# DLRM tower in raw Bass: start-up split between two engines, PE warm-up, two-stage replication of the CIN operand, reordered auxiliary-bank work, and column-packed third-layer sums

A Trainium2 kernel in raw Bass, reviewed for correctness before it was run.

## The reference

~~~python
import numpy as np
import jax
import jax.numpy as jnp
def _softmax(x, axis=-1):
    return jax.nn.softmax(x, axis=axis)
def _gelu(x):
    return jax.nn.gelu(x, approximate=True)
def _silu(x):
    return jax.nn.silu(x)
def _sigmoid(x):
    return jax.nn.sigmoid(x)
def _layernorm(x, axis=-1, eps=1e-05):
    m = jnp.mean(x, axis=axis, keepdims=True)
    v = jnp.var(x, axis=axis, keepdims=True)
    return (x - m) / jnp.sqrt(v + eps)
def _scatter_add(tgt, idx, src, axis=0):
    return tgt.at[idx].add(src)
def _segment_sum(src, seg, n):
    return jax.ops.segment_sum(src, seg, n)
kernel_name = 'mk_dlrm_tower_d1_rec_r8_7ca2cd'
def setup_inputs(seed: int=0):
    np.random.seed(seed)
    _w = jnp.asarray
    def _rec_inputs():
        import jax
        import jax.numpy as jnp
        _tk = jax.random.key(seed)
        dense_ctx = jax.random.normal(jax.random.fold_in(_tk, 190), (512, 16), jnp.float32)
        ids = jnp.stack([jax.random.randint(jax.random.fold_in(_tk, 200 + f), (512,), 0, v, jnp.int32) for f, v in enumerate([1000, 1000, 1000, 1000, 125000, 1250, 1000, 1000, 1250, 1250, 1000, 12500, 12500, 125000, 1000, 1000, 12500, 12500, 1000, 1000, 125000, 12500, 1250, 125000])], axis=1)
        tbl_0 = 0.05 * jax.random.normal(jax.random.fold_in(_tk, 500 + 0), (1000, 16), jnp.float32)
        tbl_1 = 0.05 * jax.random.normal(jax.random.fold_in(_tk, 500 + 1), (1000, 16), jnp.float32)
        tbl_2 = 0.05 * jax.random.normal(jax.random.fold_in(_tk, 500 + 2), (1000, 16), jnp.float32)
        tbl_3 = 0.05 * jax.random.normal(jax.random.fold_in(_tk, 500 + 3), (1000, 16), jnp.float32)
        tbl_4 = 0.05 * jax.random.normal(jax.random.fold_in(_tk, 500 + 4), (125000, 16), jnp.float32)
        tbl_5 = 0.05 * jax.random.normal(jax.random.fold_in(_tk, 500 + 5), (1250, 16), jnp.float32)
        tbl_6 = 0.05 * jax.random.normal(jax.random.fold_in(_tk, 500 + 6), (1000, 16), jnp.float32)
        tbl_7 = 0.05 * jax.random.normal(jax.random.fold_in(_tk, 500 + 7), (1000, 16), jnp.float32)
        tbl_8 = 0.05 * jax.random.normal(jax.random.fold_in(_tk, 500 + 8), (1250, 16), jnp.float32)
        tbl_9 = 0.05 * jax.random.normal(jax.random.fold_in(_tk, 500 + 9), (1250, 16), jnp.float32)
        tbl_10 = 0.05 * jax.random.normal(jax.random.fold_in(_tk, 500 + 10), (1000, 16), jnp.float32)
        tbl_11 = 0.05 * jax.random.normal(jax.random.fold_in(_tk, 500 + 11), (12500, 16), jnp.float32)
        tbl_12 = 0.05 * jax.random.normal(jax.random.fold_in(_tk, 500 + 12), (12500, 16), jnp.float32)
        tbl_13 = 0.05 * jax.random.normal(jax.random.fold_in(_tk, 500 + 13), (125000, 16), jnp.float32)
        tbl_14 = 0.05 * jax.random.normal(jax.random.fold_in(_tk, 500 + 14), (1000, 16), jnp.float32)
        tbl_15 = 0.05 * jax.random.normal(jax.random.fold_in(_tk, 500 + 15), (1000, 16), jnp.float32)
        tbl_16 = 0.05 * jax.random.normal(jax.random.fold_in(_tk, 500 + 16), (12500, 16), jnp.float32)
        tbl_17 = 0.05 * jax.random.normal(jax.random.fold_in(_tk, 500 + 17), (12500, 16), jnp.float32)
        tbl_18 = 0.05 * jax.random.normal(jax.random.fold_in(_tk, 500 + 18), (1000, 16), jnp.float32)
        tbl_19 = 0.05 * jax.random.normal(jax.random.fold_in(_tk, 500 + 19), (1000, 16), jnp.float32)
        tbl_20 = 0.05 * jax.random.normal(jax.random.fold_in(_tk, 500 + 20), (125000, 16), jnp.float32)
        tbl_21 = 0.05 * jax.random.normal(jax.random.fold_in(_tk, 500 + 21), (12500, 16), jnp.float32)
        tbl_22 = 0.05 * jax.random.normal(jax.random.fold_in(_tk, 500 + 22), (1250, 16), jnp.float32)
        tbl_23 = 0.05 * jax.random.normal(jax.random.fold_in(_tk, 500 + 23), (125000, 16), jnp.float32)
        _rk = jax.random.fold_in(_tk, 7)
        W_top1 = 0.0693375 * jax.random.normal(jax.random.fold_in(_tk, 801), (208, 512), jnp.float32)
        W_top2 = 0.0441942 * jax.random.normal(jax.random.fold_in(_tk, 802), (512, 256), jnp.float32)
        W_top3 = 0.0625 * jax.random.normal(jax.random.fold_in(_tk, 803), (256, 1), jnp.float32)
        b_top1 = jnp.zeros((512,), jnp.float32)
        b_top2 = jnp.zeros((256,), jnp.float32)
        return (dense_ctx, ids, tbl_0, tbl_1, tbl_2, tbl_3, tbl_4, tbl_5, tbl_6, tbl_7, tbl_8, tbl_9, tbl_10, tbl_11, tbl_12, tbl_13, tbl_14, tbl_15, tbl_16, tbl_17, tbl_18, tbl_19, tbl_20, tbl_21, tbl_22, tbl_23, W_top1, b_top1, W_top2, b_top2, W_top3)
    dense_ctx, ids, tbl_0, tbl_1, tbl_2, tbl_3, tbl_4, tbl_5, tbl_6, tbl_7, tbl_8, tbl_9, tbl_10, tbl_11, tbl_12, tbl_13, tbl_14, tbl_15, tbl_16, tbl_17, tbl_18, tbl_19, tbl_20, tbl_21, tbl_22, tbl_23, W_top1, b_top1, W_top2, b_top2, W_top3 = _rec_inputs()
    def _L0_rec_setup():
        import jax, jax.numpy as jnp
        import numpy as np
        B, F, D = (512, 24, 16)
        LAYER_SIZES = [64, 64, 64]
        def _cin_forward(X0, Ws):
            F_ = X0.shape[1]
            Xk = X0
            outs = []
            for W in Ws:
                H_prev = Xk.shape[1]
                Wr = W.reshape(F_, H_prev, W.shape[1])
                Xk = jnp.einsum('bfd,bhd,fho->bod', X0, Xk, Wr)
                outs.append(Xk.sum(axis=2))
            return jnp.concatenate(outs, axis=1)
        key = jax.random.key(seed)
        k0, k1, k2, k3 = jax.random.split(key, 4)
        X0 = jax.random.normal(k0, (B, F, D), dtype=jnp.float32)
        prev = F
        Ws = []
        for k, h in zip((k1, k2, k3), LAYER_SIZES):
            Ws.append(jax.random.normal(k, (prev * F, h), dtype=jnp.float32) * 0.01)
            prev = h
        return {'X0': X0, 'W0': Ws[0], 'W1': Ws[1], 'W2': Ws[2]}
    _L0_rec_all = _L0_rec_setup()
    _L0_rec_in = {k: v for k, v in _L0_rec_all.items() if k in ('W0', 'W1', 'W2')}
    del _L0_rec_all
    return {'dense_ctx': dense_ctx, 'ids': ids, 'tbl_0': tbl_0, 'tbl_1': tbl_1, 'tbl_2': tbl_2, 'tbl_3': tbl_3, 'tbl_4': tbl_4, 'tbl_5': tbl_5, 'tbl_6': tbl_6, 'tbl_7': tbl_7, 'tbl_8': tbl_8, 'tbl_9': tbl_9, 'tbl_10': tbl_10, 'tbl_11': tbl_11, 'tbl_12': tbl_12, 'tbl_13': tbl_13, 'tbl_14': tbl_14, 'tbl_15': tbl_15, 'tbl_16': tbl_16, 'tbl_17': tbl_17, 'tbl_18': tbl_18, 'tbl_19': tbl_19, 'tbl_20': tbl_20, 'tbl_21': tbl_21, 'tbl_22': tbl_22, 'tbl_23': tbl_23, 'W_top1': W_top1, 'b_top1': b_top1, 'W_top2': W_top2, 'b_top2': b_top2, 'W_top3': W_top3, 'L0_rec_W0': _L0_rec_in['W0'], 'L0_rec_W1': _L0_rec_in['W1'], 'L0_rec_W2': _L0_rec_in['W2']}
def reference(dense_ctx, ids, tbl_0, tbl_1, tbl_2, tbl_3, tbl_4, tbl_5, tbl_6, tbl_7, tbl_8, tbl_9, tbl_10, tbl_11, tbl_12, tbl_13, tbl_14, tbl_15, tbl_16, tbl_17, tbl_18, tbl_19, tbl_20, tbl_21, tbl_22, tbl_23, W_top1, b_top1, W_top2, b_top2, W_top3, L0_rec_W0, L0_rec_W1, L0_rec_W2):
    import jax
    import jax.numpy as jnp
    def _L0_rec_ref(X0, W0, W1, W2):
        import jax, jax.numpy as jnp
        import numpy as np
        B, F, D = (512, 24, 16)
        LAYER_SIZES = [64, 64, 64]
        def _cin_forward(X0, Ws):
            F_ = X0.shape[1]
            Xk = X0
            outs = []
            for W in Ws:
                H_prev = Xk.shape[1]
                Wr = W.reshape(F_, H_prev, W.shape[1])
                Xk = jnp.einsum('bfd,bhd,fho->bod', X0, Xk, Wr)
                outs.append(Xk.sum(axis=2))
            return jnp.concatenate(outs, axis=1)
        return _cin_forward(X0, (W0, W1, W2))
    e = jnp.stack([tbl_0[ids[:, 0]], tbl_1[ids[:, 1]], tbl_2[ids[:, 2]], tbl_3[ids[:, 3]], tbl_4[ids[:, 4]], tbl_5[ids[:, 5]], tbl_6[ids[:, 6]], tbl_7[ids[:, 7]], tbl_8[ids[:, 8]], tbl_9[ids[:, 9]], tbl_10[ids[:, 10]], tbl_11[ids[:, 11]], tbl_12[ids[:, 12]], tbl_13[ids[:, 13]], tbl_14[ids[:, 14]], tbl_15[ids[:, 15]], tbl_16[ids[:, 16]], tbl_17[ids[:, 17]], tbl_18[ids[:, 18]], tbl_19[ids[:, 19]], tbl_20[ids[:, 20]], tbl_21[ids[:, 21]], tbl_22[ids[:, 22]], tbl_23[ids[:, 23]]], axis=1)
    z = _L0_rec_ref(e, L0_rec_W0, L0_rec_W1, L0_rec_W2)
    z = z.reshape(z.shape[0], -1)
    h = jnp.concatenate([z, dense_ctx], axis=1)
    h = jnp.maximum(h @ W_top1 + b_top1, 0.0)
    h = jnp.maximum(h @ W_top2 + b_top2, 0.0)
    y = h @ W_top3
    return y
_drawn_inputs = setup_inputs
def setup_inputs(seed=0):
    import zlib
    import numpy as np
    out = dict(_drawn_inputs(seed))
    spreads = {'b_top1': (0.0, 0.1), 'b_top2': (0.0, 0.1)}
    factors = {'tbl_0': 8.0,
     'tbl_1': 8.0,
     'tbl_2': 8.0,
     'tbl_3': 8.0,
     'tbl_4': 8.0,
     'tbl_5': 8.0,
     'tbl_6': 8.0,
     'tbl_7': 8.0,
     'tbl_8': 8.0,
     'tbl_9': 8.0,
     'tbl_10': 8.0,
     'tbl_11': 8.0,
     'tbl_12': 8.0,
     'tbl_13': 8.0,
     'tbl_14': 8.0,
     'tbl_15': 8.0,
     'tbl_16': 8.0,
     'tbl_17': 8.0,
     'tbl_18': 8.0,
     'tbl_19': 8.0,
     'tbl_20': 8.0,
     'tbl_21': 8.0,
     'tbl_22': 8.0,
     'tbl_23': 8.0,
     'L0_rec_W0': 8.0,
     'L0_rec_W1': 8.0,
     'L0_rec_W2': 8.0}
    for name, (base, spread) in spreads.items():
        noise = np.random.default_rng([zlib.crc32(name.encode()), seed]).standard_normal(out[name].shape)
        drawn = base * np.exp(spread * noise) if base else spread * noise
        out[name] = jnp.asarray(drawn.astype(out[name].dtype))
    for name, factor in factors.items():
        out[name] = (out[name] * factor).astype(out[name].dtype)
    return out
~~~

## The kernel before

This version passed the check below.

~~~python
from contextlib import ExitStack
import numpy as np
import concourse.bass as bass
from concourse import mybir
B, F, D = 512, 24, 16
H = 64
PARTS = 3
XR = PARTS * F
TILES = B // 128
PAIRS = 2 * TILES
HB = 32
N = HB * D
LAST = TILES - 1
KD = F // 2 + 1
KC = 5
C1 = -(-KD // KC)
U2 = 8
V2 = 16
I2, J2 = F // U2, H // V2
QH = H // 32
GB = 8
GP = HB // GB
GC = (F + 1) * GB
M1, M2 = 512, 256
Q1, Q2 = M1 // 128, M2 // 128
def dlrm_tower(nc, ids, tables, dense_t, w0a, w0b, w1, w2, wt1, bt1, wt2, bt2, wt3,
               sel_a1, sel_b1, sel_x0, sel_n, eye_f, eye_b, mask, out):
    f32, bf16, i32 = mybir.dt.float32, mybir.dt.bfloat16, mybir.dt.int32
    ALU, ACT, AX = mybir.AluOpType, mybir.ActivationFunctionType, mybir.AxisListType
    L1_OPS, OPS = 3, 3 + 2 * I2
    SLOTS = [(0, 1), (2, 3), (0, 1), (2,), (3,), (0,), (1,), (2,), (3,)]
    def ops(p, idx):
        if isinstance(p, int) and p == -1:
            return idx + 1
        n = p * OPS + (idx + L1_OPS + 1)
        return n - L1_OPS if isinstance(p, int) and p == PAIRS - 1 else n
    def slot_free(p, idx):
        first, last = isinstance(p, int) and p <= 0, isinstance(p, int) and p == PAIRS - 1
        if idx in (0, 1):
            if first:
                return None if p == -1 else ops(-1, 2)
            return ops(p - 1, (6, 8)[idx])
        if idx == 2:
            return ops(p, 0)
        if idx in (3, 4):
            return ops(p - 1, 8) if last else ops(p, 1)
        if idx in (5, 6):
            return ops(p - 1, 6) if last else ops(p, 2)
        return ops(p, idx - 4)
    AUX6 = ["T1", "X0n_e", "X2T_e", "G1_e", "X0n_o", "X2T_o", "G1_o"]
    AUX7 = ["T0", "A1_e0", "A1_e1", "G0_e", "A1_o0", "A1_o1", "G0_o"]
    PRE6, PRE7 = 1, 5
    B_COPIES = 16 * 2 * U2
    def aux6(t, name):
        order = [x for x in AUX6 if x[0] != "T"] if isinstance(t, int) else AUX6
        return t * len(AUX6) + (PRE6 + order.index(name) + 1)
    def aux7(t, name):
        order = [x for x in AUX7 if x[0] == "G"] if isinstance(t, int) else AUX7
        return t * len(AUX7) + (PRE7 + order.index(name) + 1)
    with ExitStack() as ctx:
        def sb(name, shape, dt=f32):
            return ctx.enter_context(nc.sbuf_tensor(name, shape, dt))
        def psum(name, shape):
            return ctx.enter_context(nc.psum_tensor(name, shape, f32))
        def sem(name):
            return ctx.enter_context(nc.semaphore(name))
        ids_sb = sb("ids_sb", [128, TILES, F], i32)
        w0a_sb = sb("w0a_sb", [128, C1, H])
        w0b_sb = sb("w0b_sb", [128, C1, H])
        w0_sb = sb("w0_sb", [128, C1, H])
        w1_sb = sb("w1_sb", [128, I2, J2, H])
        w2_sb = sb("w2_sb", [128, F, H])
        wt1a_sb = sb("wt1a_sb", [128, M1])
        wt1b_sb = sb("wt1b_sb", [H + D, M1])
        wt2_sb = sb("wt2_sb", [128, Q1, M2])
        wt3_sb = sb("wt3_sb", [128, Q2])
        bt1_sb = sb("bt1_sb", [128, Q1])
        bt2_sb = sb("bt2_sb", [128, Q2])
        sel_a1_sb = sb("sel_a1_sb", [XR, 128], bf16)
        sel_b1_sb = sb("sel_b1_sb", [XR, C1, 128], bf16)
        sel_x0_sb = sb("sel_x0_sb", [XR, I2, 128], bf16)
        sel_n_sb = sb("sel_n_sb", [XR, F], bf16)
        eye_f_sb = sb("eye_f_sb", [128, 128])
        eye_b_sb = sb("eye_b_sb", [128, 128], bf16)
        mask_sb = sb("mask_sb", [128, GB])
        emb = sb("emb", [128, TILES, F, D])
        rest = sb("rest", [128, D, F])
        parts = sb("parts", [128, D, PARTS, F], bf16)
        x0t = sb("x0t", [XR, PAIRS * 2 * N], bf16)
        a1 = sb("a1", [128, 2, 2, N])
        z1a = sb("z1a", [128, 2, 2, N])
        z1b = sb("z1b", [128, 2, N])
        x1q = sb("x1q", [32, 2, QH, N])
        bx = sb("bx", [128, 2, 2, J2, N])
        z2 = sb("z2", [128, I2, 2, J2, N])
        x2_sb = sb("x2_sb", [128, N])
        x2t = sb("x2t", [128, GP, 128])
        bd = sb("bd", [128, 2 * GP, F + 1, GB])
        g_sb = sb("g_sb", [128, F + 1, PAIRS, HB])
        s1 = sb("s1", [128, PAIRS, HB])
        in_a = sb("in_a", [128, PAIRS, 2, HB])
        in_b = sb("in_b", [H + D, PAIRS, 2, HB])
        h1 = z2[:, 0, 0]
        h2 = z2[:, 0, 1, 0:Q2]
        y_sb = sb("y_sb", [1, B])
        ring = psum("ring", [128, 4, N])
        x1_ps = psum("x1_ps", [128, N])
        x2_ps = psum("x2_ps", [128, N])
        ps6 = psum("ps6", [128, N])
        ps7 = psum("ps7", [128, N])
        ids_in = sem("ids_in")
        consts_in = sem("consts_in")
        w0_in = sem("w0_in")
        w_in = sem("w_in")
        rows_landed = sem("rows_landed")
        split_step = sem("split_step")
        parts_ready = sem("parts_ready")
        w0_ready = sem("w0_ready")
        reps_ready = sem("reps_ready")
        z_ready = sem("z_ready")
        x1_done = sem("x1_done")
        l2_done = sem("l2_done")
        s1_ready = sem("s1_ready")
        b_copied = sem("b_copied")
        b_ready = sem("b_ready")
        aux6_full, aux6_free = sem("aux6_full"), sem("aux6_free")
        aux7_full, aux7_free = sem("aux7_full"), sem("aux7_free")
        x0t_ready = sem("x0t_ready")
        a1_ready = sem("a1_ready")
        bd_ready = sem("bd_ready")
        sum_cols = sem("sum_cols")
        x2_copied = sem("x2_copied")
        x2t_ready = sem("x2t_ready")
        g_ready = sem("g_ready")
        z3_done = sem("z3_done")
        in_ready_v, in_ready_a = sem("in_ready_v"), sem("in_ready_a")
        h1_done = sem("h1_done")
        h1_ready_v, h1_ready_a = sem("h1_ready_v"), sem("h1_ready_a")
        h2_done = sem("h2_done")
        h2_ready_v, h2_ready_a = sem("h2_ready_v"), sem("h2_ready_a")
        y_done, y_ready, y_out = sem("y_done"), sem("y_ready"), sem("y_out")
        block = ctx.enter_context(nc.Block())
        def split(builder, engine, e, t):
            hi, mid, lo = (parts[:, :, k, :] for k in range(PARTS))
            builder.tensor_copy(hi, e).then_inc(split_step, 1)
            engine.wait_ge(split_step, 3 * t + 1)
            builder.tensor_tensor(rest[:], e, hi, ALU.subtract).then_inc(split_step, 1)
            engine.wait_ge(split_step, 3 * t + 2)
            builder.tensor_copy(mid, rest[:]).then_inc(split_step, 1)
            engine.wait_ge(split_step, 3 * t + 3)
            builder.tensor_tensor(lo, rest[:], mid, ALU.subtract).then_inc(parts_ready, 1)
        @block.sync
        def _(sp):
            sp.dma_start(ids_sb[:], ids).then_inc(ids_in, 16)
            for dst, src in ((eye_b_sb, eye_b), (sel_a1_sb, sel_a1), (sel_b1_sb, sel_b1), (sel_x0_sb, sel_x0)):
                sp.dma_start(dst[:], src).then_inc(consts_in, 16)
            for dst, src in ((w0a_sb, w0a), (w0b_sb, w0b)):
                sp.dma_start(dst[:], src).then_inc(w0_in, 16)
            for dst, src in ((w1_sb[:], w1), (sel_n_sb[:], sel_n), (mask_sb[:], mask), (eye_f_sb[:], eye_f),
                             (w2_sb[0:H], w2), (w2_sb[H:2 * H], w2),
                             (wt1a_sb[:], wt1[0:128]), (wt1b_sb[:], wt1[128:2 * H + H + D]),
                             (wt2_sb[:], wt2), (wt3_sb[:], wt3), (bt1_sb[:], bt1), (bt2_sb[:], bt2),
                             (in_b[H:H + D].rearrange("p a s b -> p (a s b)"), dense_t)):
                sp.dma_start(dst, src).then_inc(w_in, 16)
            for p in range(PAIRS):
                if p:
                    sp.wait_ge(b_ready, B_COPIES * p)
                if p >= 2:
                    sp.wait_ge(z_ready, ops(p - 2, OPS - 1))
                sp.wait_ge(b_copied, p + 1)
                for half in range(2):
                    for u in range(U2):
                        sp.dma_start(bx[u * V2:(u + 1) * V2, p % 2, :, half::2], x1q[half * V2:(half + 1) * V2])\
                            .then_inc(b_ready, 16)
            sp.wait_ge(y_ready, 1)
            sp.dma_start(out, y_sb[:]).then_inc(y_out, 16)
            sp.wait_ge(y_out, 16)
        @block.gpsimd
        def _(pool):
            pool.wait_ge(ids_in, 16)
            for t in range(TILES):
                for f in range(F):
                    nc.gpsimd.indirect_dma_start(
                        out=emb[:, t, f, :], out_offset=None, in_=tables[f][:, :],
                        in_offset=bass.IndirectOffsetOnAxis(ap=ids_sb[:, t, f:f + 1], axis=0),
                    ).then_inc(rows_landed, 16)
                pool.wait_ge(rows_landed, 16 * F * (t + 1))
                if t:
                    pool.wait_ge(x0t_ready, 2 * t)
                    split(nc.gpsimd, pool, emb[:, t].rearrange("p f d -> p d f"), t)
        @block.vector
        def _(dve):
            def layer1(p, idx, q):
                if idx == 0:
                    if not (isinstance(p, int) and p == -1):
                        dve.wait_ge(x1_done, p + 1)
                    dve.wait_ge(a1_ready, p * 2 + 4)
                dve.wait_ge(reps_ready, ops(p, idx))
                b = SLOTS[idx][0]
                if idx < 2:
                    left = a1[:, q, idx].rearrange("p (a n) -> p a n", a=1).to_broadcast([128, 2, N])
                    nc.vector.tensor_tensor(z1a[:, idx], ring[:, b:b + 2], left, ALU.mult).then_inc(z_ready, 1)
                else:
                    nc.vector.tensor_tensor(z1b[:], ring[:, b:b + 2], a1[:, q], ALU.mult).then_inc(z_ready, 1)
            def layer2(p, i, s, q):
                if i == 0 and s == 0:
                    dve.wait_ge(b_ready, p * B_COPIES + B_COPIES)
                if s == 0 and not (isinstance(p, int) and p == 0):
                    dve.wait_ge(l2_done, p * I2 + (i + 1 - I2))
                idx = L1_OPS + 2 * i + s
                dve.wait_ge(reps_ready, ops(p, idx))
                b = SLOTS[idx][0]
                x0 = ring[:, b:b + 1].to_broadcast([128, J2, N])
                nc.vector.tensor_tensor(z2[:, i, s], x0, bx[:, q, s], ALU.mult).then_inc(z_ready, 1)
            def sum_x1(p):
                dve.wait_ge(b_copied, p + 1)
                at = s1[:, p] if isinstance(p, int) else s1[:, bass.ds(p, 1)].rearrange("p a b -> p (a b)")
                nc.vector.reduce_sum(at, x1_ps[:].rearrange("p (d b) -> p b d", b=HB), AX.X).then_inc(s1_ready, 1)
            def period(p, q, last=False):
                if not last:
                    for idx in range(L1_OPS):
                        layer1(p, idx, 1 - q)
                for i in range(I2):
                    for s in range(2):
                        layer2(p, i, s, q)
                    if i == 0 and not last:
                        sum_x1(p + 1)
            dve.wait_ge(w_in, 16 * 13)
            for q in range(2 * GP):
                last_col = nc.vector.tensor_copy(bd[:, q, F, :], mask_sb[:])
            last_col.then_inc(sum_cols, 1)
            dve.wait_ge(w0_in, 32)
            nc.vector.tensor_tensor(w0_sb[:], w0a_sb[:], w0b_sb[:], ALU.add).then_inc(w0_ready, 1)
            dve.wait_ge(rows_landed, 16 * F)
            split(nc.vector, dve, emb[:, 0].rearrange("p f d -> p d f"), 0)
            for idx in range(L1_OPS):
                layer1(-1, idx, 0)
            sum_x1(0)
            period(0, 0)
            with dve.Fori(0, LAST) as t:
                period(t * 2 + 1, 1)
                period(t * 2 + 2, 0)
            period(PAIRS - 1, 1, last=True)
            for s in range(2):
                nc.vector.tensor_copy(in_a[0:H, :, s, :], s1[s * H:(s + 1) * H])
            dve.wait_ge(g_ready, 2 * PAIRS)
            for s in range(2):
                cp = nc.vector.tensor_copy(in_a[H:2 * H, :, s, :], g_sb[s * H:(s + 1) * H, F])
            cp.then_inc(in_ready_v, 1)
            for q in range(1, Q1, 2):
                dve.wait_ge(h1_done, q + 1)
                nc.vector.tensor_scalar(h1[:, q], ring[:, q], bt1_sb[:, q:q + 1], 0.0,
                                        ALU.add, ALU.max).then_inc(h1_ready_v, 1)
            dve.wait_ge(h2_done, 2)
            nc.vector.tensor_scalar(h2[:, 1], x2_ps[:], bt2_sb[:, 1:2], 0.0, ALU.add, ALU.max)\
                .then_inc(h2_ready_v, 1)
            dve.wait_ge(y_done, 1)
            nc.vector.tensor_copy(y_sb[:], ps6[0:1, :]).then_inc(y_ready, 1)
        @block.tensor
        def _(pe):
            def cols(p, s):
                return x0t[:, p * (2 * N) + s * N:p * (2 * N) + (s + 1) * N] if isinstance(p, int) else \
                    x0t[:, bass.ds(p * (2 * N) + s * N, N)]
            def select(dst, sel, p, s):
                return nc.tensor.matmul(dst, sel, cols(p, s), start=True, stop=True)
            def reps(p, idx):
                free = slot_free(p, idx)
                if free is not None:
                    pe.wait_ge(z_ready, free)
                if idx < 2:
                    todo = [(sel_b1_sb[:, c], idx) for c in range(2)]
                elif idx == 2:
                    todo = [(sel_b1_sb[:, 2], s) for s in range(2)]
                else:
                    i, s = divmod(idx - L1_OPS, 2)
                    todo = [(sel_x0_sb[:, i], s)]
                for b, (sel, s) in zip(SLOTS[idx], todo):
                    mm = select(ring[:, b], sel, p + 1 if idx < L1_OPS else p, s)
                mm.then_inc(reps_ready, 1)
            def halves(acc, w, z, first, final):
                for s in range(2):
                    mm = nc.tensor.matmul(acc[s * H:(s + 1) * H, :], w, z(s), start=first, stop=final)
                return mm
            def main1(p, c):
                if c == 0:
                    pe.wait_ge(z_ready, ops(p, 1))
                    if not (isinstance(p, int) and p == -1):
                        pe.wait_ge(s1_ready, p + 1)
                if c == 2:
                    pe.wait_ge(z_ready, ops(p, 2))
                mm = halves(x1_ps, w0_sb[:, c], lambda s: z1b[:, s] if c == 2 else z1a[:, s, c], c == 0, c == 2)
                if c == 2:
                    mm.then_inc(x1_done, 1)
            def main2(p, i, j):
                if j == 0:
                    pe.wait_ge(z_ready, ops(p, L1_OPS + 2 * i + 1))
                    if i == 0 and not (isinstance(p, int) and p == 0):
                        pe.wait_ge(x2_copied, p * 1)
                mm = halves(x2_ps, w1_sb[:, i, j], lambda s: z2[:, i, s, j],
                            (i, j) == (0, 0), (i, j) == (I2 - 1, J2 - 1))
                if j == J2 - 1:
                    mm.then_inc(l2_done, 1)
            def transposes(tiles, part, count):
                bank, free = ((ps7, aux7_free), (ps6, aux6_free))[part]
                pe.wait_ge(parts_ready, tiles)
                if not (isinstance(count, int) and count == 1):
                    pe.wait_ge(free, count - 1)
                for d in range(8):
                    tp = nc.tensor.transpose(bank[:].bitcast(bf16)[0:XR, d * 128:(d + 1) * 128],
                                             parts[:, 8 * part + d].rearrange("p a f -> p (a f)"), eye_b_sb[:])
                tp.then_inc((aux7_full, aux6_full)[part], 1)
            def left_factor(p, s, count, tiles_in):
                pe.wait_ge(x0t_ready, tiles_in)
                pe.wait_ge(aux7_free, count - 1)
                select(ps7[:], sel_a1_sb[:], p, s).then_inc(aux7_full, 1)
            def x0_by_column(p, count):
                pe.wait_ge(aux6_free, count - 1)
                for s in range(2):
                    for g in range(GP):
                        by_group = x0t[:].rearrange("r (m g) -> r g m", g=GP)[:, g]
                        at = p * (2 * 128) + s * 128
                        c = by_group[:, at:at + 128] if isinstance(p, int) else by_group[:, bass.ds(at, 128)]
                        q = s * GP + g
                        mm = nc.tensor.matmul(ps6[:, q * F:(q + 1) * F], c, sel_n_sb[:], start=True, stop=True)
                mm.then_inc(aux6_full, 1)
            def x2_by_column(p, count):
                pe.wait_ge(x2_copied, p + 1)
                pe.wait_ge(aux6_free, count - 1)
                for g in range(GP):
                    c = x2_sb[:].rearrange("r (m g) -> r g m", g=GP)[:, g]
                    tp = nc.tensor.transpose(ps6[:, g * 128:(g + 1) * 128], c, eye_f_sb[:])
                tp.then_inc(aux6_full, 1)
            def outer_sums(p, count6, count7):
                pe.wait_ge(x2t_ready, p + 1)
                pe.wait_ge(bd_ready, p + 1)
                for g in range(GP):
                    if g == 0:
                        pe.wait_ge(aux7_free, count7 - 1)
                    if g == 2:
                        pe.wait_ge(aux6_free, count6 - 1)
                    bank = (ps7, ps6)[g // 2]
                    at = (g % 2) * GC
                    for s in range(2):
                        mm = nc.tensor.matmul(bank[s * H:(s + 1) * H, at:at + GC], x2t[:, g, s * H:(s + 1) * H],
                                              bd[:, s * GP + g].rearrange("p f b -> p (f b)"),
                                              start=True, stop=True)
                    if g == 1:
                        mm.then_inc(aux7_full, 1)
                    if g == 3:
                        mm.then_inc(aux6_full, 1)
            def early(p, t, x, last=False):
                if not last:
                    reps(p, 1)
                main2(p - 1, 1, 2)
                if not last:
                    reps(p, 2)
                main2(p - 1, 1, 3)
                reps(p, 3)
                reps(p, 4)
                if not last:
                    main1(p, 0)
                reps(p, 5)
                reps(p, 6)
                if not last:
                    main1(p, 1)
                    main1(p, 2)
                main2(p - 1, 2, 0)
                main2(p - 1, 2, 1)
                reps(p, 7)
                main2(p - 1, 2, 2)
                main2(p - 1, 2, 3)
                reps(p, 8)
                x2_by_column(p - 1, aux6(t, "X2T_" + x))
                main2(p, 0, 0)
                outer_sums(p - 1, aux6(t, "G1_" + x), aux7(t, "G0_" + x))
            def late(p, t, x, last=False):
                main2(p, 0, 1)
                if x == "e" and not last:
                    transposes(t + 2, 0, aux7(t, "T0"))
                    transposes(t + 2, 1, aux6(t, "T1"))
                main2(p, 0, 2)
                main2(p, 0, 3)
                if not last:
                    left_factor(p + 2, 0, aux7(t, "A1_%s0" % x), t * 2 + 4)
                x0_by_column(p, aux6(t, "X0n_" + x))
                if not last:
                    reps(p + 1, 0)
                main2(p, 1, 0)
                if not last:
                    left_factor(p + 2, 1, aux7(t, "A1_%s1" % x), t * 2 + 4)
                main2(p, 1, 1)
            pe.wait_ge(consts_in, 16 * 4)
            transposes(1, 0, 1)
            transposes(1, 1, 1)
            left_factor(0, 0, 2, 2)
            left_factor(0, 1, 3, 2)
            for idx in range(L1_OPS):
                reps(-1, idx)
            pe.wait_ge(w0_ready, 1)
            for c in range(C1):
                main1(-1, c)
            left_factor(1, 0, 4, 2)
            left_factor(1, 1, 5, 2)
            for idx in range(5):
                reps(0, idx)
            main1(0, 0)
            reps(0, 5)
            reps(0, 6)
            main1(0, 1)
            main1(0, 2)
            reps(0, 7)
            reps(0, 8)
            pe.wait_ge(w_in, 16 * 13)
            main2(0, 0, 0)
            with pe.Fori(0, LAST) as t:
                late(t * 2, t, "e")
                early(t * 2 + 1, t, "e")
                late(t * 2 + 1, t, "o")
                early(t * 2 + 2, t, "o")
            p = PAIRS - 1
            late(p - 1, LAST, "e", last=True)
            early(p, LAST, "e", last=True)
            late(p, LAST, "o", last=True)
            main2(p, 1, 2)
            main2(p, 1, 3)
            for j in range(J2):
                main2(p, 2, j)
            x2_by_column(p, aux6(LAST, "X2T_o"))
            outer_sums(p, aux6(LAST, "G1_o"), aux7(LAST, "G0_o"))
            pe.wait_ge(g_ready, 2 * PAIRS)
            for f in range(F):
                for s, bank in enumerate((x1_ps, x2_ps)):
                    mm = nc.tensor.matmul(bank[s * H:(s + 1) * H, 0:PAIRS * HB], w2_sb[s * H:(s + 1) * H, f],
                                          g_sb[s * H:(s + 1) * H, f].rearrange("p a b -> p (a b)"),
                                          start=(f == 0), stop=(f == F - 1))
            mm.then_inc(z3_done, 1)
            pe.wait_ge(in_ready_v, 1)
            for q in range(Q1):
                nc.tensor.matmul(ring[:, q], wt1a_sb[:, q * 128:(q + 1) * 128],
                                 in_a[:].rearrange("p a s b -> p (a s b)"), start=True, stop=False)
            pe.wait_ge(in_ready_a, 2)
            for q in range(Q1):
                nc.tensor.matmul(ring[:, q], wt1b_sb[:, q * 128:(q + 1) * 128],
                                 in_b[:].rearrange("p a s b -> p (a s b)"), start=False, stop=True)\
                    .then_inc(h1_done, 1)
            for m, bank in enumerate((x1_ps, x2_ps)):
                for q in range(Q1):
                    if m == 0:
                        pe.wait_ge((h1_ready_a, h1_ready_v)[q % 2], q // 2 + 1)
                    mm = nc.tensor.matmul(bank[:], wt2_sb[:, q, m * 128:(m + 1) * 128], h1[:, q],
                                          start=(q == 0), stop=(q == Q1 - 1))
                mm.then_inc(h2_done, 1)
            for m in range(Q2):
                pe.wait_ge((h2_ready_a, h2_ready_v)[m], 1)
                mm = nc.tensor.matmul(ps6[0:1, :], wt3_sb[:, m:m + 1], h2[:, m], start=(m == 0), stop=(m == Q2 - 1))
            mm.then_inc(y_done, 1)
        @block.scalar
        def _(act):
            def copy(dst, src):
                return nc.scalar.activation(dst, src, ACT.Copy)
            def x0t_copy(t, part, count):
                bank, full, free = ((ps7, aux7_full, aux7_free), (ps6, aux6_full, aux6_free))[part]
                act.wait_ge(full, count)
                at = x0t[:, t * 4 * N:(t + 1) * 4 * N] if isinstance(t, int) else x0t[:, bass.ds(t * (4 * N), 4 * N)]
                dst = at.rearrange("r (q d b) -> r q d b", q=4, b=HB)[:, :, 8 * part:8 * part + 8]
                src = bank[:].bitcast(bf16)[0:XR, :].rearrange("r (d q b) -> r q d b", q=4, b=HB)
                for q in range(4):
                    cp = copy(dst[:, q], src[:, q])
                cp.then_inc(free, 1)
                act.wait_ge(free, count)
                act.sem_inc(x0t_ready, 1)
            def a1_copy(parity, s, count):
                act.wait_ge(aux7_full, count)
                copy(a1[:, parity, s], ps7[:]).then_inc(aux7_free, 1)
                act.wait_ge(aux7_free, count)
                act.sem_inc(a1_ready, 1)
            def b_copy(p):
                act.wait_ge(x1_done, p + 1)
                if not (isinstance(p, int) and p == 0):
                    act.wait_ge(b_ready, p * B_COPIES)
                for s in range(2):
                    for h in range(QH):
                        at = s * H + h * 32
                        cp = copy(x1q[:, s, h], x1_ps[at:at + 32, :])
                cp.then_inc(b_copied, 1)
            def bd_build(t, p, name):
                act.wait_ge(aux6_full, aux6(t, name))
                for b in range(GB):
                    cp = nc.scalar.activation(bd[:, :, 0:F, b], ps6[:, 0:2 * GP * F].rearrange("p (q f) -> p q f", f=F),
                                              ACT.Copy, scale=mask_sb[:, b:b + 1])
                cp.then_inc(aux6_free, 1)
                act.wait_ge(aux6_free, aux6(t, name))
                act.sem_inc(bd_ready, 1)
            def x2_copy(p):
                act.wait_ge(l2_done, p * I2 + I2)
                copy(x2_sb[:], x2_ps[:]).then_inc(x2_copied, 1)
            def x2t_copy(t, name):
                act.wait_ge(aux6_full, aux6(t, name))
                copy(x2t[:].rearrange("p g c -> p (g c)"), ps6[:]).then_inc(aux6_free, 1)
                act.wait_ge(aux6_free, aux6(t, name))
                act.sem_inc(x2t_ready, 1)
            def g_copy(t, p, odd):
                x = "eo"[odd]
                for part, (bank, full, free, count) in enumerate((
                        (ps7, aux7_full, aux7_free, aux7(t, "G0_" + x)), (ps6, aux6_full, aux6_free, aux6(t, "G1_" + x)))):
                    act.wait_ge(full, count)
                    src = bank[:, 0:2 * GC].rearrange("p (g f b) -> p f b g", g=2, b=GB)
                    dst = g_sb[:].rearrange("p f a (b g) -> p f (a b) g", g=GP)
                    dst = dst[:, :, p * GB:(p + 1) * GB] if isinstance(p, int) else dst[:, :, bass.ds(p * GB, GB)]
                    dst = dst[:, :, :, 2 * part:2 * part + 2]
                    copy(dst, src).then_inc(free, 1)
                    act.wait_ge(free, count)
                    act.sem_inc(g_ready, 1)
            def early(p, t, odd, last=False):
                if not last:
                    b_copy(p + 1)
                x2_copy(p - 1)
                x2t_copy(t, "X2T_" + "eo"[odd])
                g_copy(t, p - 1, odd)
            def late(p, t, odd, last=False):
                x = "eo"[odd]
                if not last:
                    if not odd:
                        x0t_copy(t + 1, 0, aux7(t, "T0"))
                        x0t_copy(t + 1, 1, aux6(t, "T1"))
                    a1_copy(odd, 0, aux7(t, "A1_%s0" % x))
                bd_build(t, p, "X0n_" + x)
                if not last:
                    a1_copy(odd, 1, aux7(t, "A1_%s1" % x))
            x0t_copy(0, 0, 1)
            x0t_copy(0, 1, 1)
            for s in range(2):
                a1_copy(0, s, 2 + s)
            b_copy(0)
            for s in range(2):
                a1_copy(1, s, 4 + s)
            b_copy(1)
            act.wait_ge(w_in, 16 * 13)
            act.wait_ge(sum_cols, 1)
            with act.Fori(0, LAST) as t:
                late(t * 2, t, 0)
                early(t * 2 + 1, t, 0)
                late(t * 2 + 1, t, 1)
                early(t * 2 + 2, t, 1)
            late(PAIRS - 2, LAST, 0, True)
            early(PAIRS - 1, LAST, 0, last=True)
            late(PAIRS - 1, LAST, 1, True)
            x2_copy(PAIRS - 1)
            x2t_copy(LAST, "X2T_o")
            g_copy(LAST, PAIRS - 1, 1)
            act.wait_ge(z3_done, 1)
            for s, bank in enumerate((x1_ps, x2_ps)):
                copy(in_b[0:H, :, s, :], bank[s * H:(s + 1) * H, 0:PAIRS * HB].rearrange("p (a b) -> p a b", b=HB))\
                    .then_inc(in_ready_a, 1)
            for q in range(0, Q1, 2):
                act.wait_ge(h1_done, q + 1)
                nc.scalar.activation(h1[:, q], ring[:, q], ACT.Relu, bias=bt1_sb[:, q:q + 1])\
                    .then_inc(h1_ready_a, 1)
            act.wait_ge(h2_done, 1)
            nc.scalar.activation(h2[:, 0], x1_ps[:], ACT.Relu, bias=bt2_sb[:, 0:1]).then_inc(h2_ready_a, 1)
def _field_pairs():
    rows = []
    for c in range(C1):
        for p in range(128):
            k, f = c * KC + p // F, p % F
            ok = p < KC * F and (k < KD - 1 or (k == KD - 1 and f < F // 2))
            rows.append((f, (f + k) % F) if ok else None)
    return rows
def kernel(**inputs):
    import ml_dtypes
    import concourse.bacc as _bacc
    from concourse.bass_utils import run_bass_kernel_spmd as _run
    x = {k: np.asarray(v) for k, v in inputs.items()}
    bf = ml_dtypes.bfloat16
    w0 = x["L0_rec_W0"]
    w0a = np.zeros((C1 * 128, H), w0.dtype)
    w0b = np.zeros((C1 * 128, H), w0.dtype)
    sel_b1 = np.zeros((F, C1, 128), bf)
    for r, fh in enumerate(_field_pairs()):
        if fh is None:
            continue
        f, h = fh
        w0a[r] = w0[f * F + h]
        if f != h:
            w0b[r] = w0[h * F + f]
        sel_b1[h, r // 128, r % 128] = 1
    by_block = lambda w: np.ascontiguousarray(w.reshape(C1, 128, H).transpose(1, 0, 2))
    w1 = x["L0_rec_W1"].reshape(I2, U2, J2, V2, H).transpose(1, 3, 0, 2, 4).reshape(128, I2, J2, H)
    w2 = x["L0_rec_W2"].reshape(F, H, H).transpose(1, 0, 2)
    sel_a1 = np.zeros((F, 128), bf)
    sel_x0 = np.zeros((F, I2, 128), bf)
    for p in range(KC * F):
        sel_a1[p % F, p] = 1
    for i in range(I2):
        for p in range(128):
            sel_x0[U2 * i + p // V2, i, p] = 1
    three = lambda a: np.concatenate([a] * PARTS, axis=0)
    mask = np.zeros((128, GB), np.float32)
    for p in range(128):
        mask[p, p % GB] = 1
    arrays = {
        "ids": x["ids"].reshape(TILES, 128, F).transpose(1, 0, 2),
        "dense_t": x["dense_ctx"].T,
        "w0a": by_block(w0a), "w0b": by_block(w0b), "w1": w1, "w2": w2,
        "wt1": x["W_top1"], "bt1": x["b_top1"].reshape(Q1, 128).T,
        "wt2": x["W_top2"].reshape(Q1, 128, M2).transpose(1, 0, 2), "bt2": x["b_top2"].reshape(Q2, 128).T,
        "wt3": x["W_top3"].reshape(Q2, 128).T,
        "sel_a1": three(sel_a1), "sel_b1": three(sel_b1), "sel_x0": three(sel_x0),
        "sel_n": three(np.eye(F, dtype=bf)), "eye_f": np.eye(128, dtype=np.float32),
        "eye_b": np.eye(128, dtype=bf), "mask": mask,
    }
    for f in range(F):
        arrays[f"tbl_{f}"] = x[f"tbl_{f}"]
    arrays = {k: np.ascontiguousarray(v) for k, v in arrays.items()}
    nc = _bacc.Bacc("TRN2", target_bir_lowering=False, num_devices=1)
    aps = {k: nc.dram_tensor(k, v.shape, mybir.dt.from_np(v.dtype), kind="ExternalInput").ap()
           for k, v in arrays.items()}
    out = nc.dram_tensor("y", (B, 1), mybir.dt.float32, kind="ExternalOutput").ap()
    tables = [aps.pop(f"tbl_{f}") for f in range(F)]
    dlrm_tower(nc, tables=tables, out=out.rearrange("b o -> o b"), **aps)
    r = _run(nc, [arrays], core_ids=[0])
    return r.results[0]["y"]
~~~

## The change

The change shortens the start and tail of the tower and takes load off the DMA queues. VectorE shares the first tile's PSUM evacuations with ScalarE through the second auxiliary bank, and dummy matmuls warm TensorE while the gathers land. The layer-2 operand is first built on 32 partitions and then copied to the other three quadrants, so each pair needs seven DMAs instead of sixteen. The final layer sums even and odd fields in separate column groups, and VectorE adds the two halves.

~~~diff
--- before.py
+++ after.py
@@ -22,8 +22,9 @@
 GP = HB // GB
 GC = (F + 1) * GB
 M1, M2 = 512, 256
 Q1, Q2 = M1 // 128, M2 // 128
+WARM = 40
 def dlrm_tower(nc, ids, tables, dense_t, w0a, w0b, w1, w2, wt1, bt1, wt2, bt2, wt3,
                sel_a1, sel_b1, sel_x0, sel_n, eye_f, eye_b, mask, out):
     f32, bf16, i32 = mybir.dt.float32, mybir.dt.bfloat16, mybir.dt.int32
     ALU, ACT, AX = mybir.AluOpType, mybir.ActivationFunctionType, mybir.AxisListType
@@ -48,10 +49,10 @@
             return ops(p - 1, 6) if last else ops(p, 2)
         return ops(p, idx - 4)
     AUX6 = ["T1", "X0n_e", "X2T_e", "G1_e", "X0n_o", "X2T_o", "G1_o"]
     AUX7 = ["T0", "A1_e0", "A1_e1", "G0_e", "A1_o0", "A1_o1", "G0_o"]
-    PRE6, PRE7 = 1, 5
-    B_COPIES = 16 * 2 * U2
+    PRE6, PRE7 = 3, 3
+    B_COPIES = 16 * 3
     def aux6(t, name):
         order = [x for x in AUX6 if x[0] != "T"] if isinstance(t, int) else AUX6
         return t * len(AUX6) + (PRE6 + order.index(name) + 1)
     def aux7(t, name):
@@ -111,8 +112,9 @@
         ids_in = sem("ids_in")
         consts_in = sem("consts_in")
         w0_in = sem("w0_in")
         w_in = sem("w_in")
+        gathers_issued = sem("gathers_issued")
         rows_landed = sem("rows_landed")
         split_step = sem("split_step")
         parts_ready = sem("parts_ready")
         w0_ready = sem("w0_ready")
@@ -121,20 +123,23 @@
         x1_done = sem("x1_done")
         l2_done = sem("l2_done")
         s1_ready = sem("s1_ready")
         b_copied = sem("b_copied")
+        b_quadrant = sem("b_quadrant")
         b_ready = sem("b_ready")
         aux6_full, aux6_free = sem("aux6_full"), sem("aux6_free")
         aux7_full, aux7_free = sem("aux7_full"), sem("aux7_free")
         x0t_ready = sem("x0t_ready")
+        x0t_half = sem("x0t_half")
         a1_ready = sem("a1_ready")
         bd_ready = sem("bd_ready")
         sum_cols = sem("sum_cols")
         x2_copied = sem("x2_copied")
         x2t_ready = sem("x2t_ready")
         g_ready = sem("g_ready")
         z3_done = sem("z3_done")
         in_ready_v, in_ready_a = sem("in_ready_v"), sem("in_ready_a")
+        z3_ready = sem("z3_ready")
         h1_done = sem("h1_done")
         h1_ready_v, h1_ready_a = sem("h1_ready_v"), sem("h1_ready_a")
         h2_done = sem("h2_done")
         h2_ready_v, h2_ready_a = sem("h2_ready_v"), sem("h2_ready_a")
@@ -148,8 +153,13 @@
             engine.wait_ge(split_step, 3 * t + 2)
             builder.tensor_copy(mid, rest[:]).then_inc(split_step, 1)
             engine.wait_ge(split_step, 3 * t + 3)
             builder.tensor_tensor(lo, rest[:], mid, ALU.subtract).then_inc(parts_ready, 1)
+        def x0t_pieces(t, part, bank):
+            at = x0t[:, t * 4 * N:(t + 1) * 4 * N] if isinstance(t, int) else x0t[:, bass.ds(t * (4 * N), 4 * N)]
+            dst = at.rearrange("r (q d b) -> r q d b", q=4, b=HB)[:, :, 8 * part:8 * part + 8]
+            src = bank[:].bitcast(bf16)[0:XR, :].rearrange("r (d q b) -> r q d b", q=4, b=HB)
+            return [(dst[:, q], src[:, q]) for q in range(4)]
         @block.sync
         def _(sp):
             sp.dma_start(ids_sb[:], ids).then_inc(ids_in, 16)
             for dst, src in ((eye_b_sb, eye_b), (sel_a1_sb, sel_a1), (sel_b1_sb, sel_b1), (sel_x0_sb, sel_x0)):
@@ -168,11 +178,14 @@
                 if p >= 2:
                     sp.wait_ge(z_ready, ops(p - 2, OPS - 1))
                 sp.wait_ge(b_copied, p + 1)
                 for half in range(2):
-                    for u in range(U2):
+                    for u in range(2):
                         sp.dma_start(bx[u * V2:(u + 1) * V2, p % 2, :, half::2], x1q[half * V2:(half + 1) * V2])\
-                            .then_inc(b_ready, 16)
+                            .then_inc(b_quadrant, 16)
+                sp.wait_ge(b_quadrant, 64 * (p + 1))
+                for q in range(1, 4):
+                    sp.dma_start(bx[32 * q:32 * (q + 1), p % 2], bx[0:32, p % 2]).then_inc(b_ready, 16)
             sp.wait_ge(y_ready, 1)
             sp.dma_start(out, y_sb[:]).then_inc(y_out, 16)
             sp.wait_ge(y_out, 16)
         @block.gpsimd
@@ -183,8 +196,10 @@
                     nc.gpsimd.indirect_dma_start(
                         out=emb[:, t, f, :], out_offset=None, in_=tables[f][:, :],
                         in_offset=bass.IndirectOffsetOnAxis(ap=ids_sb[:, t, f:f + 1], axis=0),
                     ).then_inc(rows_landed, 16)
+                    if (t, f) == (0, F - 4):
+                        pool.sem_inc(gathers_issued, 1)
                 pool.wait_ge(rows_landed, 16 * F * (t + 1))
                 if t:
                     pool.wait_ge(x0t_ready, 2 * t)
                     split(nc.gpsimd, pool, emb[:, t].rearrange("p f d -> p d f"), t)
@@ -232,10 +247,24 @@
             dve.wait_ge(w0_in, 32)
             nc.vector.tensor_tensor(w0_sb[:], w0a_sb[:], w0b_sb[:], ALU.add).then_inc(w0_ready, 1)
             dve.wait_ge(rows_landed, 16 * F)
             split(nc.vector, dve, emb[:, 0].rearrange("p f d -> p d f"), 0)
+            dve.wait_ge(aux6_full, 1)
+            for dst, src in x0t_pieces(0, 1, ps6):
+                cp = nc.vector.tensor_copy(dst, src)
+            cp.then_inc(x0t_half, 1)
+            dve.wait_ge(x0t_half, 1)
+            dve.sem_inc(aux6_free, 1)
+            dve.sem_inc(x0t_ready, 1)
+            def a1_copy(q):
+                dve.wait_ge(aux6_full, 2 + q)
+                nc.vector.tensor_copy(a1[:, q, 1], ps6[:]).then_inc(aux6_free, 1)
+                dve.wait_ge(aux6_free, 2 + q)
+                dve.sem_inc(a1_ready, 1)
+            a1_copy(0)
             for idx in range(L1_OPS):
                 layer1(-1, idx, 0)
+            a1_copy(1)
             sum_x1(0)
             period(0, 0)
             with dve.Fori(0, LAST) as t:
                 period(t * 2 + 1, 1)
@@ -246,8 +275,13 @@
             dve.wait_ge(g_ready, 2 * PAIRS)
             for s in range(2):
                 cp = nc.vector.tensor_copy(in_a[H:2 * H, :, s, :], g_sb[s * H:(s + 1) * H, F])
             cp.then_inc(in_ready_v, 1)
+            for s, bank in enumerate((x1_ps, x2_ps)):
+                dve.wait_ge(in_ready_a, s + 1)
+                z3 = in_b[0:H, :, s, :]
+                nc.vector.tensor_tensor(z3, bank[H:2 * H, 0:PAIRS * HB].rearrange("p (a b) -> p a b", b=HB), z3,
+                                        ALU.add).then_inc(z3_ready, 1)
             for q in range(1, Q1, 2):
                 dve.wait_ge(h1_done, q + 1)
                 nc.vector.tensor_scalar(h1[:, q], ring[:, q], bt1_sb[:, q:q + 1], 0.0,
                                         ALU.add, ALU.max).then_inc(h1_ready_v, 1)
@@ -308,12 +342,13 @@
                 for d in range(8):
                     tp = nc.tensor.transpose(bank[:].bitcast(bf16)[0:XR, d * 128:(d + 1) * 128],
                                              parts[:, 8 * part + d].rearrange("p a f -> p (a f)"), eye_b_sb[:])
                 tp.then_inc((aux7_full, aux6_full)[part], 1)
-            def left_factor(p, s, count, tiles_in):
-                pe.wait_ge(x0t_ready, tiles_in)
-                pe.wait_ge(aux7_free, count - 1)
-                select(ps7[:], sel_a1_sb[:], p, s).then_inc(aux7_full, 1)
+            def left_factor(p, s, count, parts_in, bank=7):
+                bank, full, free = (ps7, aux7_full, aux7_free) if bank == 7 else (ps6, aux6_full, aux6_free)
+                pe.wait_ge(x0t_ready, parts_in)
+                pe.wait_ge(free, count - 1)
+                select(bank[:], sel_a1_sb[:], p, s).then_inc(full, 1)
             def x0_by_column(p, count):
                 pe.wait_ge(aux6_free, count - 1)
                 for s in range(2):
                     for g in range(GP):
@@ -381,27 +416,29 @@
                 main2(p, 0, 2)
                 main2(p, 0, 3)
                 if not last:
                     left_factor(p + 2, 0, aux7(t, "A1_%s0" % x), t * 2 + 4)
-                x0_by_column(p, aux6(t, "X0n_" + x))
-                if not last:
                     reps(p + 1, 0)
                 main2(p, 1, 0)
                 if not last:
                     left_factor(p + 2, 1, aux7(t, "A1_%s1" % x), t * 2 + 4)
+                x0_by_column(p, aux6(t, "X0n_" + x))
                 main2(p, 1, 1)
             pe.wait_ge(consts_in, 16 * 4)
+            pe.wait_ge(gathers_issued, 1)
+            for _ in range(WARM):
+                nc.tensor.matmul(x2_ps[:, 0:128], eye_b_sb[:], eye_b_sb[:], start=True, stop=True)
             transposes(1, 0, 1)
             transposes(1, 1, 1)
             left_factor(0, 0, 2, 2)
-            left_factor(0, 1, 3, 2)
+            left_factor(0, 1, 2, 2, bank=6)
             for idx in range(L1_OPS):
                 reps(-1, idx)
             pe.wait_ge(w0_ready, 1)
             for c in range(C1):
                 main1(-1, c)
-            left_factor(1, 0, 4, 2)
-            left_factor(1, 1, 5, 2)
+            left_factor(1, 0, 3, 2)
+            left_factor(1, 1, 3, 2, bank=6)
             for idx in range(5):
                 reps(0, idx)
             main1(0, 0)
             reps(0, 5)
@@ -427,19 +464,21 @@
                 main2(p, 2, j)
             x2_by_column(p, aux6(LAST, "X2T_o"))
             outer_sums(p, aux6(LAST, "G1_o"), aux7(LAST, "G0_o"))
             pe.wait_ge(g_ready, 2 * PAIRS)
-            for f in range(F):
-                for s, bank in enumerate((x1_ps, x2_ps)):
-                    mm = nc.tensor.matmul(bank[s * H:(s + 1) * H, 0:PAIRS * HB], w2_sb[s * H:(s + 1) * H, f],
-                                          g_sb[s * H:(s + 1) * H, f].rearrange("p a b -> p (a b)"),
-                                          start=(f == 0), stop=(f == F - 1))
+            for f in range(0, F, 2):
+                for odd in range(2):
+                    for s, bank in enumerate((x1_ps, x2_ps)):
+                        mm = nc.tensor.matmul(bank[odd * H:(odd + 1) * H, 0:PAIRS * HB],
+                                              w2_sb[s * H:(s + 1) * H, f + odd],
+                                              g_sb[s * H:(s + 1) * H, f + odd].rearrange("p a b -> p (a b)"),
+                                              start=(f == 0), stop=(f == F - 2))
             mm.then_inc(z3_done, 1)
             pe.wait_ge(in_ready_v, 1)
             for q in range(Q1):
                 nc.tensor.matmul(ring[:, q], wt1a_sb[:, q * 128:(q + 1) * 128],
                                  in_a[:].rearrange("p a s b -> p (a s b)"), start=True, stop=False)
-            pe.wait_ge(in_ready_a, 2)
+            pe.wait_ge(z3_ready, 2)
             for q in range(Q1):
                 nc.tensor.matmul(ring[:, q], wt1b_sb[:, q * 128:(q + 1) * 128],
                                  in_b[:].rearrange("p a s b -> p (a s b)"), start=False, stop=True)\
                     .then_inc(h1_done, 1)
@@ -460,13 +499,10 @@
                 return nc.scalar.activation(dst, src, ACT.Copy)
             def x0t_copy(t, part, count):
                 bank, full, free = ((ps7, aux7_full, aux7_free), (ps6, aux6_full, aux6_free))[part]
                 act.wait_ge(full, count)
-                at = x0t[:, t * 4 * N:(t + 1) * 4 * N] if isinstance(t, int) else x0t[:, bass.ds(t * (4 * N), 4 * N)]
-                dst = at.rearrange("r (q d b) -> r q d b", q=4, b=HB)[:, :, 8 * part:8 * part + 8]
-                src = bank[:].bitcast(bf16)[0:XR, :].rearrange("r (d q b) -> r q d b", q=4, b=HB)
-                for q in range(4):
-                    cp = copy(dst[:, q], src[:, q])
+                for dst, src in x0t_pieces(t, part, bank):
+                    cp = copy(dst, src)
                 cp.then_inc(free, 1)
                 act.wait_ge(free, count)
                 act.sem_inc(x0t_ready, 1)
             def a1_copy(parity, s, count):
@@ -522,19 +558,15 @@
                 if not last:
                     if not odd:
                         x0t_copy(t + 1, 0, aux7(t, "T0"))
                         x0t_copy(t + 1, 1, aux6(t, "T1"))
-                    a1_copy(odd, 0, aux7(t, "A1_%s0" % x))
+                    for s in range(2):
+                        a1_copy(odd, s, aux7(t, "A1_%s%d" % (x, s)))
                 bd_build(t, p, "X0n_" + x)
-                if not last:
-                    a1_copy(odd, 1, aux7(t, "A1_%s1" % x))
             x0t_copy(0, 0, 1)
-            x0t_copy(0, 1, 1)
-            for s in range(2):
-                a1_copy(0, s, 2 + s)
+            a1_copy(0, 0, 2)
             b_copy(0)
-            for s in range(2):
-                a1_copy(1, s, 4 + s)
+            a1_copy(1, 0, 3)
             b_copy(1)
             act.wait_ge(w_in, 16 * 13)
             act.wait_ge(sum_cols, 1)
             with act.Fori(0, LAST) as t:
@@ -549,9 +581,9 @@
             x2t_copy(LAST, "X2T_o")
             g_copy(LAST, PAIRS - 1, 1)
             act.wait_ge(z3_done, 1)
             for s, bank in enumerate((x1_ps, x2_ps)):
-                copy(in_b[0:H, :, s, :], bank[s * H:(s + 1) * H, 0:PAIRS * HB].rearrange("p (a b) -> p a b", b=HB))\
+                copy(in_b[0:H, :, s, :], bank[0:H, 0:PAIRS * HB].rearrange("p (a b) -> p a b", b=HB))\
                     .then_inc(in_ready_a, 1)
             for q in range(0, Q1, 2):
                 act.wait_ge(h1_done, q + 1)
                 nc.scalar.activation(h1[:, q], ring[:, q], ACT.Relu, bias=bt1_sb[:, q:q + 1])\
~~~

## The check

The check is the build for the chip, then a run in the instruction-level simulator with its race detector on. The run must end, and the outputs must be finite and agree with the reference within bounds. The ways it can end:

A. it passes
B. a data race: two accesses to the same memory (SBUF, PSUM or DRAM) that nothing orders, a PSUM bank conflict among them
C. a semaphore race: a wait that different increments can meet, or an increment or clear that is not ordered with a wait and can change what the wait sees
D. deadlock or hang: instructions wait on each other for ever, whether the build finds the cycle, the simulator stops, or the run times out
E. NaN or inf turns up in an output or on the way
F. wrong values: finite, but they differ from the reference by more than the check allows
G. a read of memory that was never written or still holds another tile's data, or an access out of bounds
H. the build refuses the kernel: no space, an operand or instruction that the hardware rules do not allow, or a check of the builder such as low-precision accumulation
I. the chip stops the program with an error

## The review, before the run

**Auxiliary bank counts.** Start-up now puts T1 and two left factors on `ps6`, and T0 and two left factors on `ps7`, which matches `PRE6, PRE7 = 3, 3`.
- On `ps6`, PE fills 1, 2, 3. The second and third fills wait for `aux6_free` 1 and 2.
- VectorE frees with `dve.sem_inc(aux6_free, 1)` and then with the two `a1_copy` completions. The loop's first T1 has count 4 and waits for 3.
- ScalarE's first `aux6_free` increment needs `aux6_full` 4. That fill comes after PE's `main1(0, 2)`, hence after VectorE's own wait for 3. No other increment can meet that wait.

**`x0t_ready`, now raised by two engines.** Nobody waits for 1. PE and GpSimd wait for 2, so both halves are required. ScalarE cannot add a third before tile 1's parts exist, and GpSimd makes those only after its wait for 2. The halves of `x0t` are disjoint: within each 512-column block, 0–255 from ScalarE and 256–511 from VectorE. `dve.wait_ge(x0t_half, 1)` makes the increments follow the copies' completion.

**`a1_ready`, also raised by two engines.** `layer1(-1, 0)` waits for 2: one from each engine. ScalarE's second increment sits behind `b_copy(0)`, which needs `x1_done`, so it cannot stand in for VectorE's. The wait for 4 takes two from each. The loop's waits for 6 and up are met by ScalarE in order. VectorE reads its own `a1` write only after `dve.wait_ge(aux6_free, 2 + q)`.

**Start-up cycle hunt.**
- VectorE's `a1_copy(1)` needs `left_factor(1, 1)`, which follows `main1(-1)`. That needs z_ready 3 and `w0_ready` 1, both already issued by VectorE.
- `sum_x1(0)` needs `b_copy(0)`, which ScalarE reaches before `a1_copy(1, 0, 3)`.
- No cycle found.

**Loop order.** PE's `ps7` order is A1_0 then A1_1, with X0n later on `ps6`. ScalarE copies both A1 halves and then runs `bd_build`, the same order. `left_factor(p + 2, 1)` now stands between ScalarE and `bd_build`. It follows `main2(p, 1, 0)`, which needs VectorE's `layer2(p, 1, 1)`. VectorE's inputs for that (`b_copied` p+2 and reps 5 and 6) are produced in `early(p)`. No cycle.

**`bx` replication.** Four DMAs raise `b_quadrant` by 64 per pair, and SP waits for `64 * (p + 1)`. Three more raise `b_ready` by 48, which is `B_COPIES`.
- Partitions 0–31 hold u = 0 and 1, and every u has the same contents, so copying the quadrant is right.
- `x1q` is rewritten only after `b_ready` reaches 48p, which follows the quadrant wait.
- `bx` is reused only after z_ready of pair p-2, and its replication reads have finished by the `b_ready` wait.
- Each SBUF side steps partitions in dim 0 only.

**Warm-up.** Forty matmuls write `x2_ps[:, 0:128]` after `consts_in` 64. Nothing reads that bank before `main2(0, 0, 0)`, whose `start=True` clears it per quadrant. `gathers_issued` depends only on `ids_in`.

**Third layer.** Bank s receives only row group s. Even fields go to partitions 0–63 and odd fields to 64–127, so the groups use separate quadrants and `start` cannot disturb the neighbour (the Trainium skill, "PSUM — Partial Sum Buffer"). Both chains start at f = 0 and stop at `F - 2` = 22. ScalarE reads `x1_ps`, then `x2_ps`. VectorE trails one bank behind through `in_ready_a`, so the two never share a bank. PE waits for `z3_ready` 2 before reading `in_b` or reusing the banks.

**Least trust.** The VectorE add takes `bank[H:2 * H, ...]` from PSUM partition 64 and `z3` from SBUF partition 0. The Trainium skill ("VectorE: DVE Perf Modes") restricts differing start partitions for two SBUF inputs, and there is one here. Only one input is PSUM. Shapes are [64, 8, 32] on both. The matmul tile at rows 64, columns 0 is also new here, but the 64-aligned starts fit the array.

**Numerics.** The copies are exact, and only the fp32 sum order of the third layer changes. No new buffer is read unwritten.

Chances: A 87%, B 3%, C 3%, D 2%, E 0.5%, F 1%, G 0.5%, H 2.5%, I 0.5%.
Forecast: A

## The result

The version passed the check.

## An earlier try

An earlier version of this change failed with a semaphore race:

~~~text
SemaphoreRace: PE (I-734) waits for semaphore $104 rows_landed >= 320, which can be met by Pool (I-165) (incremented it to 16), Pool (I-168) (incremented it to 32), Pool (I-171) (incremented it to 48), Pool (I-174) (incremented it to 64), Pool (I-177) (incremented it to 80), Pool (I-180) (incremented it to 96), Pool (I-183) (incremented it to 112), Pool (I-186) (incremented it to 128), Pool (I-189) (incremented it to 144), Pool (I-192) (incremented it to 160), Pool (I-195) (incremented it to 176), Pool (I-198) (incremented it to 192), Pool (I-201) (incremented it to 208), Pool (I-204) (incremented it to 224), Pool (I-207) (incremented it to 240), Pool (I-210) (incremented it to 256), Pool (I-213) (incremented it to 272), Pool (I-216) (incremented it to 288), Pool (I-219) (incremented it to 304), Pool (I-222) (incremented it to 320) and also by Pool (I-177) (incremented it to 80), Pool (I-180) (incremented it to 96), Pool (I-183) (incremented it to 112), Pool (I-186) (incremented it to 128), Pool (I-189) (incremented it to 144), Pool (I-192) (incremented it to 160), Pool (I-195) (incremented it to 176), Pool (I-198) (incremented it to 192), Pool (I-201) (incremented it to 208), Pool (I-204) (incremented it to 224), Pool (I-207) (incremented it to 240), Pool (I-210) (incremented it [cut]
~~~

From that version to this one:

~~~diff
--- before.py
+++ after.py
@@ -113,6 +113,7 @@
         consts_in = sem("consts_in")
         w0_in = sem("w0_in")
         w_in = sem("w_in")
+        gathers_issued = sem("gathers_issued")
         rows_landed = sem("rows_landed")
         split_step = sem("split_step")
         parts_ready = sem("parts_ready")
@@ -196,6 +197,8 @@
                         out=emb[:, t, f, :], out_offset=None, in_=tables[f][:, :],
                         in_offset=bass.IndirectOffsetOnAxis(ap=ids_sb[:, t, f:f + 1], axis=0),
                     ).then_inc(rows_landed, 16)
+                    if (t, f) == (0, F - 4):
+                        pool.sem_inc(gathers_issued, 1)
                 pool.wait_ge(rows_landed, 16 * F * (t + 1))
                 if t:
                     pool.wait_ge(x0t_ready, 2 * t)
@@ -421,7 +424,7 @@
                 x0_by_column(p, aux6(t, "X0n_" + x))
                 main2(p, 1, 1)
             pe.wait_ge(consts_in, 16 * 4)
-            pe.wait_ge(rows_landed, 16 * (F - 4))
+            pe.wait_ge(gathers_issued, 1)
             for _ in range(WARM):
                 nc.tensor.matmul(x2_ps[:, 0:128], eye_b_sb[:], eye_b_sb[:], start=True, stop=True)
             transposes(1, 0, 1)
~~~

## Which parts matter

Each of these was run through the same check:

- the change without its part at lines 172 to 238 (from `for u in range(U2):`) of the kernel before: deadlocked ("DeadlockException: Deadlock detected! / simulate(): machine quiescent with 50 timeline(s) still parked — deadlock: /   core 0 I-1509: parked on SemWait { wait: SyncWait { sync_type: semaphore, id: 119, ant_name: Some("aux7_full"), wait_mode: sem_ge_imm, wait_value: Some(1), wait_reg: None }, receive_overhead_ns: 8 }")
- the change without its part at lines 396 to 435 (from `left_factor(0, 1, 3, 2)`) of the kernel before: deadlocked ("DeadlockException: Deadlock detected! / simulate(): machine quiescent with 19 timeline(s) still parked — deadlock: /   core 0 I-1473: parked on SemWait { wait: SyncWait { sync_type: semaphore, id: 111, ant_name: Some("x1_done"), wait_mode: sem_ge_imm, wait_value: Some(1), wait_reg: None }, receive_overhead_ns: 8 }")

## Why

**The warm-up wait.** The earlier try settles this place. It held the warm-up with `pe.wait_ge(rows_landed, 16 * (F - 4))`, which is 320. Tile 0's 24 gathers are in flight together and raise that semaphore to 384 in all, so different sets of 20 can meet 320. The detector listed two such sets.

Now Pool raises a semaphore of its own once, under `if (t, f) == (0, F - 4)`, and PE waits for 1. Only that increment can meet the wait. It marks issue, not landing, which is enough here because the warm-up reads only `eye_b_sb`, covered by `consts_in`. The real transposes still wait for `parts_ready`. The `rows_landed` waits that remain ask for whole tiles (384 per tile), and Pool issues no later tile before its own wait.

**Both sides of a handshake must move together.** Leaving out lines 172 to 238 removes the Pool increment, the staged `bx` copies and VectorE's start-up copies, while PE keeps its new code.
- ScalarE's first step, `x0t_copy(0, 0, 1)`, waits for `aux7_full` 1, as the tool text shows.
- PE raises it in `transposes(1, 0, 1)`, which stands after `pe.wait_ge(gathers_issued, 1)`. Nothing raises that semaphore any more.
- With the increment back, `left_factor(0, 0, 2, 2)` would still want `x0t_ready` 2, and ScalarE alone gives 1 (not run). The printed wait is for `aux7_full` 1, which fits the missing increment; the second stall would have left ScalarE waiting for 2.

**Start-up banks.** Leaving out lines 396 to 435 sends the second left factors back to `ps7` and restores the old third-layer matmuls.
- VectorE then waits in `a1_copy(0)` for `aux6_full` 2, before `layer1(-1, 0)`. PE fills `ps6` only once before this point.
- PE goes on to `reps(-1, 2)`, which wants `z_ready` 1 from that same `layer1`. Its `main1(-1, 2)`, which raises `x1_done`, comes later.
- ScalarE stands in `b_copy(0)` waiting for `x1_done` 1, the printed line.

In the passing version each auxiliary bank has three fills and three frees before the loop, which is what `PRE6, PRE7 = 3, 3` says. The old 1 and 5 would make the first T0 wait for `aux7_free` 5 where start-up gives 3 (not run).

**Release after the copy.** VectorE waits `dve.wait_ge(x0t_half, 1)` before it raises `aux6_free` and `x0t_ready`. Raising them straight after issuing the copies would not order PE's reads of `x0t` (not run).

**Replication of `bx`.** `sp.wait_ge(b_quadrant, 64 * (p + 1))` is the full count of four DMAs per pair, so partitions 0 to 31 are complete before the three copies read them. Those raise `b_ready` by 48, equal to `B_COPIES`. `x1q` is rewritten only after that count, which follows the quadrant wait. Dropping the quadrant wait would leave one DMA reading what another writes (not run).

**Third layer.** Even fields land on partitions 0–63 and odd fields on 64–127 of both banks, so `start` at f = 0 touches separate quadrants. VectorE adds after `dve.wait_ge(in_ready_a, s + 1)`, and PE reads `in_b` only after `pe.wait_ge(z3_ready, 2)`. Keeping PE's old wait on `in_ready_a` would let it read `in_b` while VectorE rewrites it (not run).

**Not settled.** No run isolates the `bx` copies, the third-layer split or the loop reorder. None shows whether the change saves time.

## On a chip

A simulator pass does not show that the warm-up pays off. The Trainium skill ("TensorE: Matmul & The Clock Gate") says the array's clock follows a free-running activity window of about 3.4 µs and falls back after an idle one. Whether `WARM = 40` matmuls released by gather issue still leave the array warm when the transposes begin therefore needs a timed run.

## The review in hindsight

The forecast was right. What decided it was counting each shared semaphore from start-up into the loop: three fills and frees per auxiliary bank against `PRE6, PRE7 = 3, 3`, and two engines raising `x0t_ready` and `a1_ready` with no wait at an in-between value. The second left-out run stalled in that start-up exchange; the first stalled ahead of it, at the warm-up wait.

One step was thin. The warm-up wait was closed with "`gathers_issued` depends only on `ids_in`". That rules out a hang but not a semaphore race, the way the earlier try failed at this very line. The missing count was short: one `pool.sem_inc` at (0, 20), one wait for 1, no other increment.

The place given least trust, VectorE's add across partitions 64 and 0, brought no fault.

## What to carry to other kernels

Do not wait for a partial count on a semaphore that several in-flight DMAs raise, even when the wait only sets timing and guards no data: the detector counts it as a race because different completions can meet it. A wait that only sets timing can use a semaphore with a single increment, but an increment raised at issue, as here, guards no data; a wait that guards what DMAs land needs the full completion count of the DMAs issued on its semaphore up to that point, with later ones ordered after that count or after the wait, as the issuer's own wait does for `rows_landed` here. When start-up work moves to another engine or bank, recount fills, frees and loop base counts on every engine involved, since changing one side alone ended in deadlock in both left-out runs.
